# A change to a kernel

A Trainium2 kernel in Tile. Each change is traced through the code before it is run; then its result is given, and at the end why.

## The inputs

The reference program's inputs, by name, type and shape:

~~~text
x: float32 [2, 1024, 256]
ctx_1024: float32 [2, 64, 256]
mask_BxSxS2_bk1: bool [2, 1024, 64]
L0_attn_w_q: float32 [16, 256, 64]
L0_attn_w_k: float32 [16, 256, 64]
L0_attn_w_v: float32 [16, 256, 64]
L0_attn_w_o: float32 [1024, 256]
L0_xattn_W_kv: float32 [256, 512]
L0_xattn_b_kv: float32 [512]
L0_xattn_W_q: float32 [256, 256]
L0_xattn_b_q: float32 [256]
L0_xattn_W1: float32 [256, 1024]
L0_xattn_b1: float32 [1024]
L0_xattn_W2: float32 [1024, 256]
L0_xattn_b2: float32 [256]
L0_ffn_Wr: float32 [256, 8]
L0_ffn_br: float32 [8]
L0_ffn_W1: float32 [8, 256, 1024]
L0_ffn_b1: float32 [8, 1024]
L0_ffn_W2: float32 [8, 1024, 256]
L0_ffn_b2: float32 [8, 256]
L1_attn_W_qkv: float32 [256, 768]
L1_attn_b_qkv: float32 [768]
L1_attn_W_proj: float32 [256, 256]
L1_attn_b_proj: float32 [256]
L1_xattn_wq: float32 [256, 256]
L1_xattn_wk: float32 [256, 256]
L1_xattn_wv: float32 [256, 256]
L1_xattn_wo: float32 [256, 256]
L1_ffn_clip_x: float32 [1]
L1_ffn_clip_down: float32 [1]
L1_ffn_w_gate: float32 [704, 256]
L1_ffn_w_up: float32 [704, 256]
L1_ffn_w_down: float32 [256, 704]
~~~

## The kernel

This version passes the check below. Parts that the changes do not touch are left out, as marked.

~~~python
from contextlib import ExitStack
from itertools import islice
import concourse.bass as bass
import concourse.tile as tile
from concourse import mybir, bass_isa
from concourse.masks import make_identity
from concourse._compat import with_exitstack
F32 = mybir.dt.float32
BF16 = mybir.dt.bfloat16
U8 = mybir.dt.uint8
F32R = mybir.dt.float32r
I32 = mybir.dt.int32
AF = mybir.ActivationFunctionType
ALU = mybir.AluOpType
AX = mybir.AxisListType
P = 128
B, S, D = 2, 1024, 256
T = B * S
NG = 4
GT = T // NG
SK = 64
E = 8
# ... lines 23 to 25 left out
R_XK, R_XQ, R_XB1, R_MB1, R_LQ, R_LK = 0, 2, 4, 12, 76, 78
class Decoder:
# ... lines 28 to 32 left out
        self.xp = pool("x", 6)
# ... lines 34 to 37 left out
    def pool(self, name, bufs, **kw):
        return self.tc.tile_pool(name=name, bufs=bufs, reuse_waits="tile", **kw)
    def wide(self):
        return self.ps_s.tile([P, 2, 512], F32, tag="s", name="wide")
    def wides(self):
        return self.pool("ps_s", 2, space=bass.MemoryType.PSUM)
    def bank(self):
        return self.ps_t.tile([P, 512], F32, tag="t", name="bank")
# ... lines 46 to 61 left out
    def weight(self, src, parts, cols):
        w = self.wp.tile([P, 2048], F32, tag="w", name="w")
        v = w[:, : parts * cols].rearrange("p (a c) -> p a c", a=parts)
        if src is not None:
            self.nc.sync.dma_start(v, src)
        return v
# ... lines 68 to 76 left out
    def load_x(self):
        g = len(self.x)
        xg = self.xp.tile([P, 4, D], F32, tag="x", name="xg")
# ... lines 80 to 84 left out
    def constants(self):
# ... lines 86 to 94 left out
        for r, lo in ((R_LQ, 0), (R_LK, D)):
# ... lines 96 to 112 left out
        ps = self.bank()
        nc.tensor.transpose(ps[:, 0:P], rows, self.ident)
        self.cols = const.tile([P, P], F32, name="cols")
        nc.vector.tensor_copy(self.cols, ps[:, 0:P])
        ps = self.bank()
# ... lines 118 to 122 left out
    def transposed(self, xg):
        nc = self.nc
        xT = self.xp.tile([P, 2, GT], F32, tag="xT", name="xT", bufs=4)
# ... lines 126 to 133 left out
    def layernorm(self, r, by=None):
        x = self.xp.tile([P, 4, D], F32, tag="x", name="xg")
        self.normalise(x, r, range(4), by)
        return x
    def normalise(self, x, r, tiles, by=None):
        self.scaled(x, r, tiles, *self.moments(r, tiles), by)
    def moments(self, r, tiles):
        nc = self.nc
        n = len(tiles)
        mv = self.sm.tile([P, 4, 2], F32, tag="mv", name="mv")
        for k, i in enumerate(tiles):
            st = self.sm.tile([P, 6], F32, tag="st", name="st")
            nc.vector.bn_stats(st, r[:, i, :])
            nc.vector.bn_aggr(mv[:, k, :], st)
        ve = self.sm.tile([P, 4], F32, tag="ve", name="ve")
        nc.vector.tensor_scalar(ve[:, 0:n], mv[:, 0:n, 1], EPS, None, ALU.add)
        rstd = self.sm.tile([P, 4], F32, tag="rstd", name="rstd")
        nc.gpsimd.tensor_tensor(rstd[:, 0:n], ve[:, 0:n], self.nhalf[:, 0:n], ALU.pow)
        return mv, rstd
    def scaled(self, x, r, tiles, mv, rstd, by=None):
        nc = self.nc
        n = len(tiles)
        if by is nc.scalar:
            off = self.sm.tile([P, 4], F32, tag="off", name="off")
            nc.vector.scalar_tensor_tensor(
                off[:, 0:n], mv[:, 0:n, 0], -1.0, rstd[:, 0:n], ALU.mult, ALU.mult
            )
        for k, i in enumerate(tiles):
            if by is nc.scalar:
                nc.scalar.activation(
                    x[:, i, :], r[:, i, :], AF.Identity, bias=off[:, k : k + 1], scale=rstd[:, k : k + 1]
                )
            else:
                nc.vector.tensor_scalar(
                    x[:, i, :], r[:, i, :], mv[:, k, 0:1], rstd[:, k : k + 1], ALU.subtract, ALU.mult
                )
    def projected(self, aT, wo, nchunk, i0):
        ps = self.acc().rearrange("p (i d) -> p i d", i=2)
# ... lines 172 to 178 left out
    def l0_attn(self):
        nc, t = self.nc, self.t
        NP = 8
        self.load_x()
        self.load_x()
        xT = []
        with ExitStack() as s:
            pool = lambda n, k: s.enter_context(self.pool(n, k))
            qkp, pwp, pp, vp = pool("qk", 2), pool("wqkv", 1), pool("p", 2), pool("v", 2)
# ... lines 188 to 205 left out
            def project(u, k, blk):
                ps = self.bank()
                for c in range(2):
                    nc.tensor.matmul(
                        ps, lhsT=wqkv[u, k][:, c, :], rhs=xT[2 * (u // NP) + blk][:, c, :],
                        start=c == 0, stop=c == 1,
                    )
                if k == 0:
                    st = qs[u, blk] = qkp.tile([P, 2, 512], F32, tag="q", name="q", bufs=3)
                    self.evac(st[:, 0, :], ps, 0.125, by=nc.scalar)
                else:
                    if blk == 0:
                        ks[u] = qkp.tile([P, 3, 512], F32, tag="k", name="k")
                    st = ks[u]
                    self.evac(st[:, blk, :], ps, by=nc.scalar)
                if k == 0 or blk:
                    for h in range(2):
                        nc.sync.dma_start(st[own[1 - h], 1 + k, :], st[own[h], k, :])
            def values(u, part):
                if part == 0:
                    vals[u] = vp.tile([P, 8, P], F32, tag="v", name="v")
                ps = self.bank()[:, 0 : 2 * P].rearrange("p (k c) -> p k c", c=P)
                for k in range(2):
                    kt = 2 * part + k
                    for c in range(2):
                        nc.tensor.matmul(
                            ps[:, k, :], lhsT=xT[2 * (u // NP) + kt // 4][:, c, kt % 4 * P : (kt % 4 + 1) * P],
                            rhs=wqkv[u, 2][:, c, :], start=c == 0, stop=c == 1,
                        )
                self.evac(vals[u][:, 2 * part : 2 * part + 2, :], ps, by=nc.scalar)
            prob = {}
            def scores(n):
                if n >= steps:
                    return
                u, qt = divmod(n, 8)
                sc = [self.wide(), self.wide()]
# ... lines 242 to 252 left out
                sums = self.sm.tile([P, 2, 2], F32, tag="sums", name="sums")
# ... lines 254 to 259 left out
            def most(n, h):
                if n < steps:
                    sc, nm, _, _ = prob[n, h]
                    nc.vector.tensor_reduce(nm, sc, AX.XY, ALU.max, negate=True)
            def exponentials(n, h):
                if n < steps:
                    sc, nm, sums, p = prob[n, h]
# ... lines 267 to 270 left out
            def divided(n):
                if n < steps:
                    sums = prob[n, 0][2]
# ... lines 274 to 277 left out
            turned, blocks = {}, {}
            def turn(n, h):
                if not 0 <= n < steps:
                    return
                m, qt = divmod(n, 2)
# ... lines 283 to 287 left out
            def move(n):
                m, qt = divmod(n, 2)
                if qt == 0 or not 0 <= n < steps:
                    return
                to = turned[m] = tp.tile([P, 8, 4, P], F32, tag="turned", name="turned")
# ... lines 293 to 324 left out
            res, nxT = {}, [None] * NG
            def output(half, g, i):
# ... lines 327 to 342 left out
            moments = {}
# ... lines 344 to 346 left out
            def onward(g):
# ... lines 348 to 351 left out
            steps = B * NP * 8
            extra = {}
            def at(n, f, *args):
                extra.setdefault(n, []).append((f, args))
# ... lines 356 to 362 left out
            for u in range(B * NP):
                first = 8 * u
# ... lines 365 to 385 left out
            def others(n):
                for f, args in extra.pop(n, ()):
                    f(*args)
            engines = {
# ... lines 390 to 449 left out
        ps = self.bank()
# ... lines 451 to 464 left out
        ps = self.bank()
# ... lines 466 to 475 left out
    def x0_ask(self, g, xT):
        nc = self.nc
        x = self.xp.tile([P, 4, D], F32, tag="x", name="xg")
        qT = self.xqT[g] = x.rearrange("p a c -> p (a c)").rearrange("p (m q) -> p m q", m=2)
        for m in range(2):
            ps = self.bank()
            for c in range(2):
                nc.tensor.matmul(
                    ps, lhsT=self.xwq[:, c, m * P : (m + 1) * P], rhs=xT[:, c, :],
                    start=c == 0, stop=c == 1,
                )
            bias = self.cols[:, R_XQ + m : R_XQ + m + 1]
            if g == 0:
                nc.scalar.activation(qT[:, m, :], ps, AF.Identity, bias=bias)
            else:
                nc.vector.tensor_scalar(qT[:, m, :], ps, bias, None, ALU.add)
    def l0_xattn(self):
        nc, t = self.nc, self.t
        w1 = self.weight(t["L0_xattn_W1"].rearrange("(c p) o -> p c o", p=P), 2, 4 * D)
        w2 = self.weight(t["L0_xattn_W2"].rearrange("(f p) o -> p f o", p=P), 8, D)
        wr = self.gp.tile([P, 2, E], F32, name="wr")
        nc.sync.dma_start(wr, t["L0_ffn_Wr"].rearrange("(c p) e -> p c e", p=P))
        with ExitStack() as s:
            two = s.enter_context(self.pool("xa2", 2))
            kT, v, qT = self.xkT, self.xv, self.xqT
            prob, pT, oT, hT, res, xT = {}, {}, {}, {}, {}, {}
            def queries(g):
                if g >= NG:
# ... lines 504 to 508 left out
                if g:
                    self.x0_ask(g, self.xT[g])
            def softmax(g):
                if g >= NG:
                    return
                b = g // 2
                sc = self.acc() if g else self.bank()
                sc = sc[:, 0 : 4 * SK].rearrange("p (i k) -> p i k", k=SK)
                for i in range(4):
                    for c in range(2):
                        nc.tensor.matmul(
                            sc[:, i, :], lhsT=qT[g][:, c, i * P : (i + 1) * P],
# ... lines 521 to 524 left out
                nc.vector.tensor_reduce(nm, sc, AX.X, ALU.max, negate=True)
                p = prob[g] = two.tile(wide4, F32, tag="xp", name="xp")
                nc.vector.tensor_tensor(p, sc, nm.unsqueeze(2).to_broadcast(wide4), ALU.add)
                nc.scalar.activation(p, p, AF.Exp)
                sum_ = self.sm.tile([P, 4], F32, tag="sum4", name="sum4")
                nc.vector.tensor_reduce(sum_, p, AX.X, ALU.add)
# ... lines 531 to 533 left out
            def turn(g):
                if g >= NG:
                    return
                ps = self.bank()
                for i in range(4):
                    nc.tensor.transpose(ps[0:SK, i * P : (i + 1) * P], prob[g][:, i, :], self.ident)
                pT[g] = two.tile([SK, GT], F32, tag="xpT", name="xpT")
                self.evac(pT[g], ps[0:SK, :])
            def mix(g):
                if g >= NG:
                    return
                oT[g] = two.tile([P, 2, GT], F32, tag="xoT", name="xoT")
                for m in range(2):
                    ps = self.bank()
# ... lines 548 to 551 left out
            def up(g, f):
                if f == 0:
                    hT[g] = two.tile([P, 8, GT], F32, tag="xhT", name="xhT")
                ps = self.wide()
# ... lines 556 to 561 left out
                for k in range(2):
                    nc.scalar.activation(
                        hT[g][:, f + k, :], ps[:, k, :], AF.Gelu,
                        bias=self.cols[:, R_XB1 + f + k : R_XB1 + f + k + 1],
                    )
            def down(g, i):
                ps = self.bank()[:, 0:D]
# ... lines 569 to 574 left out
                if i == 3:
                    self.x[g] = self.layernorm(res[g])
            def onward(g):
                if g >= 0:
                    xT[g] = self.transposed(self.x[g])
            def logits(g):
                if g < 0:
                    return
                ps = self.bank()[:, 0 : 4 * E].rearrange("p (n e) -> p n e", e=E)
                for n in range(4):
                    for c in range(2):
                        nc.tensor.matmul(
                            ps[:, n, :], lhsT=xT[g][:, c, n * P : (n + 1) * P], rhs=wr[:, c, :],
# ... lines 588 to 596 left out
            steps = iter(())
            def some():
                for _ in range(3):
                    next(steps, None)
            with self.tc.manual_schedule(engines={mybir.EngineType.PE}):
# ... lines 602 to 608 left out
                for g in range(NG):
# ... lines 610 to 612 left out
                    onward(g - 1)
                    queries(g + 1)
                    some()
                    if g < 2:
                        self.ends[g]()
# ... lines 618 to 622 left out
                    if g > 0:
                        self.xT[g - 1] = xT[g - 1]
                    if g in (1, 2):
                        self.tokens(g - 1)
                    if g == 2:
                        self.rest = self.entmax(0)
                        steps = islice(self.rest, 4)
# ... lines 630 to 639 left out
            def last_onward():
                onward(NG - 1)
                self.xT[NG - 1] = xT[NG - 1]
            self.last_group = [last_onward, lambda: logits(NG - 1)]
    def entmax(self, b):
        nc = self.nc
        NT = T // P // B
        full, wide, PAD = [P, NT, E], [P, 2, NT, E], 4
# ... lines 648 to 650 left out
        sums = [tile_(f"es{k}", [P, 2, NT, PAD + E]) for k in range(3)]
        mean = tile_("emean", wide)
        tau, sum_ = tile_("etau", [P, NT]), tile_("esum", [P, NT])
        p = self.gates[b] = self.gp.tile(full, F32, name=f"gates{b}")
        if b == 0:
            self.inv = tile_("einv", wide)
# ... lines 657 to 660 left out
        for t in sums:
            nc.gpsimd.memset(t[:, :, :, 0:PAD], 0.0)
        at = lambda k, back=0: sums[k][:, :, :, PAD - back : PAD + E - back]
# ... lines 664 to 668 left out
        nc.vector.tensor_tensor(z, srt, srt[:, :, 0:1].to_broadcast(full), ALU.subtract)
# ... lines 670 to 678 left out
        nc.vector.tensor_tensor(u, u, q, ALU.subtract)
# ... lines 680 to 683 left out
        nc.vector.tensor_tensor(sq, m, sq, ALU.subtract)
        nc.vector.tensor_tensor(g, sq, z, ALU.is_gt)
        nc.vector.scalar_tensor_tensor(g, g, -4.0, sq, ALU.mult, ALU.add)
        nc.vector.tensor_reduce(tau, g, AX.X, ALU.max)
        yield
        nc.vector.tensor_tensor(u, xs, srt[:, :, 0:1].to_broadcast(full), ALU.subtract)
        nc.vector.tensor_tensor(u, u, tau.unsqueeze(2).to_broadcast(full), ALU.subtract)
        nc.vector.scalar_tensor_tensor(p, u, 0.0, u, ALU.max, ALU.mult)
        nc.vector.tensor_reduce(sum_, p, AX.X, ALU.add)
# ... lines 693 to 696 left out
    def left(self, engines, a11, a12, a21, a22, s):
        one, two = engines
        one.tensor_tensor(s[0], a21, a22, ALU.add)
        one.tensor_tensor(a21, a11, a21, ALU.subtract)
        two.tensor_tensor(s[1], s[0], a11, ALU.subtract)
        two.tensor_tensor(s[2], a12, s[1], ALU.subtract)
        return {1: a11, 2: a12, 3: s[2], 4: a22, 5: s[0], 6: s[1], 7: a21}
    def right(self, by, b11, b12, b21, b22, s):
        by.tensor_tensor(s[0], b12, b11, ALU.subtract)
        by.tensor_tensor(b12, b22, b12, ALU.subtract)
        by.tensor_tensor(s[1], b22, s[0], ALU.subtract)
        by.tensor_tensor(s[2], b21, s[1], ALU.subtract)
        return {1: b11, 2: b21, 3: b22, 4: s[2], 5: s[0], 6: s[1], 7: b12}
    def tokens(self, g):
        x, h = self.xT[g], GT // 2
        sums = self.xp.tile([P, 4, D], F32, tag="x", name="xg")
        self.halves[g] = self.right(
            self.nc.gpsimd, x[:, 0, 0:h], x[:, 0, h:GT], x[:, 1, 0:h], x[:, 1, h:GT],
            [sums[:, k, :] for k in range(3)],
        )
    def l0_ffn(self):
        nc, t = self.nc, self.t
        HT = GT // 2
        with ExitStack() as s:
            ready = self.prepare(s.enter_context(self.pool("prep", 1)))
            two = s.enter_context(self.pool("moe2", 2))
            one = s.enter_context(self.pool("moe1", 1))
            units = s.enter_context(self.pool("ps_u", 4, space=bass.MemoryType.PSUM))
            accs, w1, w2, up, down, act = {}, {}, {}, {}, {}, {}
            def load(e):
                w1[e] = self.weight(t["L0_ffn_W1"][e].rearrange("(c p) f -> p c f", p=P), 2, 4 * D)
                w2[e] = self.weight(t["L0_ffn_W2"][e].rearrange("(f p) d -> p f d", p=P), 8, D)
            def first(e):
                w, h = w1.pop(e), 2 * D
                sums = self.gp.tile([P, 3, h], F32, tag="w1s", name="w1s")
                up[e] = self.left(
                    (nc.gpsimd, nc.gpsimd), w[:, 0, 0:h], w[:, 1, 0:h], w[:, 0, h : 2 * h],
                    w[:, 1, h : 2 * h], [sums[:, k, :] for k in range(3)],
                )
            def second(e):
                w, h = w2.pop(e), D // 2
                sums = self.gp.tile([P, 3, 4, h], F32, tag="w2s", name="w2s")
                down[e] = self.right(
                    nc.gpsimd, w[:, 0:4, 0:h], w[:, 0:4, h:D], w[:, 4:8, 0:h], w[:, 4:8, h:D],
                    [sums[:, k] for k in range(3)],
                )
            def begin(b):
                gT = one.tile([E, S], F32, tag="gT", name="gT")
                for h in range(2):
                    ps = self.bank()
# ... lines 747 to 750 left out
                    self.evac(gT[:, h * GT : (h + 1) * GT], ps[0:E, :])
                    yield
                for h in range(2):
                    g = 2 * b + h
                    a = accs[g] = self.rp.tile([P, 4, D], F32, tag="r", name="r")
                    for i in range(0, 4, 2):
                        ps = self.bank().rearrange("p (i d) -> p i d", i=2)
# ... lines 758 to 767 left out
            def hidden(e, g):
                hT = two.tile([P, 8, GT], F32, name="mhT")
# ... lines 770 to 773 left out
                def relu(i, z, cols):
                    for m in range(2):
                        f = 4 * i + 2 * z + m
                        col = R_MB1 + e * 8 + f
                        nc.scalar.activation(
                            hT[:, f, cols], hT[:, f, cols], AF.Relu, bias=self.cols[:, col : col + 1]
                        )
                def product(z, k):
                    at = int(k in (2, 5, 3))
                    if k in (1, 2):
                        ps[z][at] = units.tile([P, 2, HT], F32, tag="u", name="unit")
# ... lines 785 to 791 left out
                    while late:
                        late.pop(0)()
# ... lines 794 to 799 left out
                    elif k == 7:
                        nc.scalar.copy(part(1, 1, z), v)
                        nc.vector.tensor_tensor(part(1, 1, z), c, part(1, 1, z), ALU.add)
                        late.append(lambda: relu(1, z, slice(HT, GT)))
                    elif k == 3:
                        nc.vector.tensor_tensor(part(0, 1, z), v, part(0, 1, z), ALU.add)
                        late.append(lambda: relu(0, z, slice(0, GT)))
                    elif k == 4:
                        for m in range(2):
                            f = 4 + 2 * z + m
                            col = R_MB1 + e * 8 + f
                            nc.vector.tensor_scalar(
                                hT[:, f, 0:HT], v[:, m, :], self.cols[:, col : col + 1], 0.0, ALU.add, ALU.max
                            )
                return product
            def sums(e, g):
                h = act.pop((e, g))
                s = one.tile([P, 3, 4, HT], F32, tag="hs", name="hs")
                engines = (nc.vector, nc.vector if (e, g) == steps[-1] else nc.gpsimd)
                return self.left(
                    engines, h[:, 0:4, 0:HT], h[:, 4:8, 0:HT], h[:, 0:4, HT:GT],
                    h[:, 4:8, HT:GT], [s[:, k] for k in range(3)],
                )
            def gather(e, g, h):
                ps = [None, None]
                def product(k):
                    at = int(k in (2, 5, 3))
                    if k in (1, 2):
                        ps[at] = self.bank() if at else self.acc()
# ... lines 829 to 836 left out
                    for m in range(2):
                        a = accs[g][:, 2 * i + m, d * P : (d + 1) * P]
# ... lines 839 to 847 left out
            steps = [(e, g) for e in range(E) for g in range(NG)]
            gates = self.entmax(1)
            load(0)
            first(0)
            second(0)
            nxT = [None] * NG
            def normed(g):
                self.x[g] = self.layernorm(accs[g])
            def turned(g):
                nxT[g] = self.transposed(self.x[g])
            engines = {mybir.EngineType.PE, mybir.EngineType.DVE, mybir.EngineType.Activation}
            with self.tc.manual_schedule(engines=engines):
                start = [begin(b) for b in range(B)]
                mixed = None
                for n in range(len(steps) + 1):
                    jobs = {}
                    for k in range(4):
                        if n == 3:
                            jobs[k] = lambda: next(start[1])
                    if n == 0:
                        jobs[5], jobs[8] = self.last_group
                        jobs[7] = lambda: [None for _ in self.rest]
                        for k in range(11, 15):
                            jobs[k] = lambda: next(start[0])
                    for k in {1: (4, 7, 10, 13), 2: (8, 12)}.get(n, ()):
                        jobs[k] = lambda: next(gates)
                    if n > 3:
                        jobs[14] = lambda: next(ready, None)
                    if n >= len(steps) - NG + 2:
# ... lines 877 to 882 stand in the diff
                        load(n // NG + 1)
                    for i, k in enumerate(order):
                        if isinstance(k, int):
                            if b:
                                b(k)
                        elif a:
                            a(*k)
                        if i in jobs:
                            jobs[i]()
                    if n == 0:
                        for _ in start[0]:
                            pass
                        self.tokens(2)
                        self.tokens(3)
                    if n == 2:
                        for _ in gates:
                            pass
                    if n % NG == NG - 1 and n // NG + 1 < E:
                        first(n // NG + 1)
                    if n % NG == 0 and 0 < n < len(steps):
                        second(n // NG)
                    if a:
# ... lines 905 to 920 stand in the diff
                nc.gpsimd.memset(f, 0.0)
                for a in range(k, 4, 2):
                    nc.gpsimd.memset(f[32 * a : 32 * a + 32, :], 1.0)
                pick.append(one.tile([P, P], F32R, name=f"pick{k}"))
# ... lines 925 to 949 stand in the diff
                    vals[b] = qkp.tile([P, 8, 288], F32, tag="v", name="v", bufs=2)
                    nc.gpsimd.memset(vals[b], 1.0)
                heads = vals[b][:, :, 0:272].rearrange("p k (h i) -> p k h i", i=17)
                ps = self.bank().rearrange("p (i c) -> p i c", c=D)
                for i in range(2):
                    kt = 2 * k + i
                    for c in range(2):
                        nc.tensor.matmul(
                            ps[:, i, :], lhsT=self.xT[2 * b + kt // 4][:, c, (kt % 4) * P : (kt % 4 + 1) * P],
                            rhs=w[:, c, 2 * D : 3 * D], start=c == 0, stop=c == 1,
                        )
                for i in range(2):
                    nc.vector.tensor_tensor(
                        heads[:, 2 * k + i, :, 0:16], ps[:, i, :].rearrange("p (h i) -> p h i", i=16),
                        self.lbv.rearrange("p (h i) -> p h i", i=16), ALU.add,
                    )
            stack = {}
            def stacks(b, jp, name):
                st = stack[b, jp, name] = stp.tile([P, S], F32R, tag=name, name=f"{name}st", bufs=4)
                for a in range(2):
                    at = 32 * (jp % 4) + 16 * a
                    by = nc.scalar if a and b == 0 and jp < 2 else nc.sync
                    for i, x in enumerate((0, 1, 0, 1) if name == "q" else (0, 0, 1, 1)):
                        by.dma_start(
                            st[64 * a + 16 * i : 64 * a + 16 * i + 16, :].bitcast(F32),
                            parts[name][x][at : at + 16, :],
# ... lines 976 to 982 stand in the diff
                qt, kb = divmod(u % 8, 2)
                b, quad, qb = steps[n]
                jp = 2 * quad + k
# ... lines 986 to 999 stand in the diff
                    )
            def shifts(n):
                if n >= len(steps):
                    return
                nm = self.sm.tile([P, 4, 4], F32, tag="nm8", name="nm8")
                nc.vector.tensor_tensor(nm, most[n][:, 0], most[n][:, 1], ALU.min)
                hi = self.sm.tile([P, 4, 4], F32R, tag="nmh", name="nmh")
                nc.vector.tensor_copy(hi, nm)
                nc.vector.tensor_copy(cz[:, :, :, 0], hi.bitcast(F32))
                nc.vector.tensor_tensor(cz[:, :, :, 1], nm, hi.bitcast(F32), ALU.subtract)
                ps = self.bank()
                for qt in range(4):
                    nc.tensor.transpose(
                        ps[:, qt * P : (qt + 1) * P], cz[:, qt].rearrange("p a c -> p (a c)"), self.ident
                    )
                shift[n] = stp.tile([P, 512], F32R, tag="c", name="c")
                self.evac(shift[n], ps)
            def products(n, kt):
                b, quad, qb = steps[n]
                ps = [self.wide(), self.wide()]
                for k in range(2):
                    q, keys = (stack[b, 2 * quad + k, name] for name in "qk")
                    for a in range(2):
                        rows = slice(64 * a, 64 * a + 64)
# ... lines 1024 to 1027 left out
                for k in range(2):
                    for a in range(2):
                        rows = slice(64 * a, 64 * a + 64)
# ... lines 1031 to 1034 left out
                slot = self.weight(None, 2, S)
# ... lines 1036 to 1041 left out
            def mix(n, kt, pT):
                b, quad, qb = steps[n]
                if kt == 0:
                    mixed[n] = self.acc()
                for a in range(4):
                    h, o = 4 * quad + a, 32 * a
# ... lines 1048 to 1051 left out
            raw, tok = {}, {}
            def taken(n):
                raw[n] = rawp.tile([P, 512], F32, tag="raw", name="raw")
                self.evac(raw[n], mixed.pop(n), by=nc.scalar)
            def quotient(n):
                b, quad, qb = steps[n]
                if quad == 0:
# ... lines 1059 to 1061 left out
                ps = self.bank().rearrange("p (t h i) -> p t h i", t=4, h=4)
                for qt in range(4):
                    nc.tensor.transpose(
                        ps[:, qt].rearrange("p h i -> p (h i)"), raw[n][:, qt * P : (qt + 1) * P], self.ident
# ... lines 1066 to 1068 left out
                nc.vector.tensor_tensor(
                    tok[b, qb][:, :, quad, :].rearrange("p t (h i) -> p t h i", i=16), ps[:, :, :, 0:16],
                    rz.unsqueeze(3).to_broadcast([P, 4, 4, 16]), ALU.mult,
                )
            aT, nxT = {}, [None] * NG
            def turned(g):
                a_tok = tok[g // 2, g % 2]
                aT[g] = self.weight(None, 2, GT)
                for c in range(2):
                    ps = self.bank()
# ... lines 1079 to 1084 left out
            def output(g):
                r = self.rp.tile([P, 4, D], F32, tag="r", name="r")
                nc.gpsimd.tensor_tensor(
                    r, self.x[g], self.lbp.unsqueeze(1).to_broadcast([P, 4, D]), ALU.add
                )
                for i in range(0, 4, 2):
                    ps = self.bank().rearrange("p (i d) -> p i d", i=2)
                    for k in range(2):
                        for c in range(2):
                            nc.tensor.matmul(
                                ps[:, k, :], lhsT=aT[g][:, c, (i + k) * P : (i + k + 1) * P],
                                rhs=wo[:, c, :], start=c == 0, stop=c == 1,
# ... lines 1097 to 1140 stand in the diff
                    now = products(*divmod(unit, 8)) if unit < last else None
                    maxima(2 * unit + 19)
                    if late:
                        mix(*late)
                    late = now
# ... lines 1146 to 1151 stand in the diff
        nc.vector.tensor_scalar(v, v, by, QMAX, ALU.mult, ALU.min)
        nc.vector.tensor_scalar(v, v, -QMAX - 1.0, MAGIC, ALU.max, ALU.add)
        tail.tensor_scalar(out, v, -MAGIC, 1.0, ALU.add, ALU.mult)
    def prepare(self, tmp):
        nc, t, late = self.nc, self.t, self.late
        H = 16
        self.lbv = late.tile([P, D], F32, name="lbv")
        nc.sync.dma_start(self.lbv, t["L1_attn_b_qkv"][2 * D : 3 * D].partition_broadcast(P))
        self.lbp = late.tile([P, D], F32, name="lbp")
        nc.sync.dma_start(self.lbp, t["L1_attn_b_proj"].partition_broadcast(P))
        mask = tmp.tile([P, T // P, SK], U8, name="mask")
        nc.sync.dma_start(mask, t["mask_BxSxS2_bk1"].rearrange("b (n p) k -> p (b n) k", p=P))
# ... lines 1164 to 1166 left out
        nc.vector.tensor_reduce(
            self.ofhead, self.ident.rearrange("p (h i) -> p h i", i=16), AX.X, ALU.add
# ... lines 1169 to 1171 left out
        for name in ("wq", "wo", "wk", "wv"):
            w = tmp.tile([P, 2, D], F32, tag="lxw", name="lxw")
            nc.sync.dma_start(w, t["L1_xattn_" + name].rearrange("(o p) d -> p o d", p=P))
            ps = self.bank()
# ... lines 1176 to 1187 left out
        ps = self.bank()
# ... lines 1189 to 1202 left out
        ps = self.bank()
# ... lines 1204 to 1212 left out
        for k in range(2):
            rows = slice(k * SK, (k + 1) * SK)
# ... lines 1215 to 1222 left out
        def scales(w, n, name):
            sc = late.tile([P, 2, n], F32, name=name)
            nc.vector.tensor_reduce(sc[:, 0, :], w, AX.X, ALU.max, apply_absolute_value=True)
            nc.vector.tensor_scalar(sc[:, 0, :], sc[:, 0, :], 1.0 / QMAX, None, ALU.mult)
            nc.vector.reciprocal(sc[:, 1, :], sc[:, 0, :])
            return sc[:, 0, :], sc[:, 1, :]
        def turned(out, ps_parts):
# ... lines 1230 to 1237 left out
        for name in ("w_gate", "w_up"):
            w = self.weight(None, NI, D)
# ... lines 1240 to 1243 left out
            sc, rc = scales(w, NI, f"sc_{name}")
# ... lines 1245 to 1251 left out
            for d in range(2):
                turned(wT[:, d, :], [(c * P, wq[:, c, d * P : (d + 1) * P]) for c in range(NI)])
                yield
            self.wgu.append((wT, sc))
        w = self.weight(None, 2, self.I)
# ... lines 1257 to 1264 left out
        for c in range(NI):
            n = P if c < NI - 1 else last
            turned(self.wdT[0:n, c, :], [(d * P, wq[:, d, c * P : c * P + n]) for d in range(2)])
# ... lines 1268 to 1271 left out
        ps = self.bank()
# ... lines 1273 to 1282 left out
    def l1_xattn(self):
        nc = self.nc
        H, NT = 16, T // P
        kblk = self.weight(None, 4, 512).rearrange("p (b m) (h k) -> p b m h k", b=B, k=SK)
        blk = [P, 8, SK]
        for b in range(B):
            for m in range(2):
                nc.vector.tensor_tensor(
                    kblk[:, b, m],
                    self.lxkT[:, m, b * SK : (b + 1) * SK].unsqueeze(1).to_broadcast(blk),
                    self.ofhead.unsqueeze(2).to_broadcast(blk), ALU.mult,
                )
        self.xm = self.late.tile([P, 2 * NG], F32, name="xm")
        with ExitStack() as s:
            pool = lambda n, k: s.enter_context(self.pool(n, k))
            qp, pp, ptp, op = pool("lxq", 2), pool("lxp", 4), pool("lxpT", 3), pool("lxo", 3)
            qT, prob, turned, tok, tokT, res, new = {}, {}, {}, {}, {}, {}, {}
            wide = [P, H, SK]
            def queries(g):
                qT[g] = qp.tile([P, 2, GT], F32, tag="lxqT", name="lxqT")
                for m in range(2):
                    ps = self.bank()
                    for c in range(2):
                        nc.tensor.matmul(
                            ps, lhsT=self.lxwqT[:, c, m * P : (m + 1) * P], rhs=self.xT[g][:, c, :],
# ... lines 1308 to 1310 left out
            def softmax(n):
# ... lines 1312 to 1314 left out
                p = pp.tile(wide, F32, tag="lxp", name="lxp")
                nc.gpsimd.memset(p, -1e10)
                ps = self.wide()
# ... lines 1318 to 1322 left out
                nc.vector.copy_predicated(
                    p, self.keep[:, n, :].unsqueeze(1).to_broadcast(wide),
# ... lines 1325 to 1327 left out
                nc.vector.tensor_reduce(nm, p, AX.X, ALU.max, negate=True)
                nc.gpsimd.tensor_tensor(p, p, nm.unsqueeze(2).to_broadcast(wide), ALU.add)
                nc.scalar.activation(p, p, AF.Exp)
                prob[n] = p
            def turn(n):
                p = prob.pop(n)
                turned[n] = ptp.tile([P, 8, P], F32, tag="lxpT", name="lxpT")
                for half in range(2):
                    ps = self.bank()
                    for k in range(4):
                        m = half * 4 + k
# ... lines 1339 to 1342 left out
                    self.evac(
                        turned[n][:, half * 4 : half * 4 + 4, :], ps.rearrange("p (k q) -> p k q", q=P),
                        by=nc.vector if half else nc.scalar,
                    )
            def mix(n):
# ... lines 1348 to 1350 left out
                for m in range(8):
                    nc.tensor.matmul(
                        ps[:, 2 * m : 2 * m + 2, :], lhsT=turned[n][:, m, :],
# ... lines 1354 to 1362 left out
            def back(n):
                if not 0 <= n < NT:
                    return
                ps = self.bank()
# ... lines 1367 to 1372 left out
            def output(n):
# ... lines 1374 to 1378 left out
                ps = self.bank()[:, 0:D]
# ... lines 1380 to 1384 left out
                if i == 2:
                    new[g] = self.xp.tile([P, 4, D], F32, tag="x", name="xg")
                tiles = {2: range(3), 3: range(3, 4)}.get(i)
                if tiles:
                    self.normalise(new[g], res[g], tiles)
                    k = 2 * g + i - 2
                    nc.vector.tensor_reduce(
                        self.xm[:, k : k + 1], new[g][:, tiles.start : tiles.stop, :], AX.XY, ALU.max,
                        apply_absolute_value=True,
                    )
                if i == 3:
                    self.x[g] = new[g]
            with self.tc.manual_schedule(engines={mybir.EngineType.PE}):
                queries(0)
# ... lines 1399 to 1404 stand in the diff
                    if n < NT:
                        turn(n)
                    output(n - 3)
                    back(n - 2)
                    mix(n - 1)
    I, NI = 704, 6
    def l1_ffn(self, out):
        nc = self.nc
        NI, last = self.NI, self.I - 5 * P
        rows = lambda c: P if c < NI - 1 else last
        (wgT, sg), (wuT, su) = self.wgu
        with ExitStack() as s:
            pool = lambda n, k: s.enter_context(self.pool(n, k))
            one, two = pool("lf1", 1), pool("lf2", 2)
            def whole_scale(parts, k, name):
                sc = one.tile([P, 4], F32, name=name)
                nc.vector.tensor_reduce(sc[:, 0:1], parts, AX.X, ALU.max)
                ps = self.bank()
                nc.tensor.transpose(ps[0:1, 0:P], sc[:, 0:1], self.ident)
                nc.vector.tensor_reduce(sc[0:1, 1:2], ps[0:1, 0:P], AX.X, ALU.max)
                nc.tensor.matmul(
                    ps[:, P : P + 1], lhsT=ones[0:1, :], rhs=sc[0:1, 1:2], start=True, stop=True
                )
                nc.vector.tensor_scalar(
                    sc[:, 2:3], ps[:, P : P + 1], self.sig[:, k : k + 1], 1.0 / QMAX, ALU.mult, ALU.mult
                )
                nc.vector.reciprocal(sc[:, 3:4], sc[:, 2:3])
                return sc[:, 2:3], sc[:, 3:4]
            magic = one.tile([P, 1], F32, name="magic")
            nc.gpsimd.memset(magic, MAGIC)
            ones = one.tile([1, P], F32, name="onesrow")
            nc.gpsimd.memset(ones, 1.0)
            h = one.tile([P, NI, T], F32, name="h")
            hm = one.tile([P, NI * NG], F32, name="hm")
            nc.gpsimd.memset(hm, 0.0)
            sx, rx = whole_scale(self.xm, 0, "wsx")
            for sc in (sg, su):
                nc.vector.tensor_scalar(sc, sc, sx, None, ALU.mult)
            def integers(out, v):
                nc.vector.tensor_scalar(out, v, MAGIC + QMAX, MAGIC, ALU.min, ALU.subtract)
                nc.vector.tensor_scalar(out, out, -QMAX - 1.0, None, ALU.max)
            def quantised(g):
                v = self.rp.tile([P, 4, D], F32, tag="r", name="r")
                xq = two.tile([P, 4, D], BF16, name="xq")
                for k in range(0, 4, 2):
                    i = slice(k, k + 2)
                    nc.scalar.activation(v[:, i, :], self.x[g][:, i, :], AF.Identity, bias=magic, scale=rx)
                    integers(xq[:, i, :], v[:, i, :])
                xqT = two.tile([P, 2, GT], BF16, name="xqT")
                for c in range(2):
# ... lines 1455 to 1459 left out
                    self.evac(xqT[:, c, :], ps[:, 0:GT])
                return xqT
            xqT = quantised(0)
            for g in range(NG):
                now = xqT
                for c in range(NI):
                    n = rows(c)
                    ps = self.wide()
                    for k, wT in enumerate((wgT, wuT)):
# ... lines 1469 to 1473 left out
                    sl = two.tile([P, GT], F32, name="sl", bufs=3)
# ... lines 1475 to 1477 left out
                    hv = h[0:n, c, g * GT : (g + 1) * GT]
# ... lines 1479 to 1481 left out
                    k = c * NG + g
                    nc.vector.tensor_reduce(
                        hm[0:n, k : k + 1], hv, AX.X, ALU.max, apply_absolute_value=True
                    )
                    if c == 2 and g + 1 < NG:
# ... lines 1487 to 1489 left out
            for g in range(NG):
                hq = self.weight(None, 1, 2048)[:, 0, :].bitcast(BF16)[:, 0 : NI * GT].rearrange(
                    "p (c q) -> p c q", c=NI
                )
                ps = [self.wide(), self.wide()]
                sums = [ps[i // 2][:, i % 2, 0:D] for i in range(4)]
                for c in range(NI):
                    n = rows(c)
                    hv = h[0:n, c, g * GT : (g + 1) * GT]
                    nc.scalar.activation(hv, hv, AF.Identity, bias=magic[0:n, :], scale=rh[0:n, :])
                    integers(hq[0:n, c, :], hv)
                    for i in range(4):
                        nc.tensor.matmul(
                            sums[i], lhsT=hq[0:n, c, i * P : (i + 1) * P], rhs=self.wdT[0:n, c, :],
# ... lines 1504 to 1506 left out
                for i in range(4):
                    nc.vector.tensor_tensor(r[:, i, :], sums[i], self.srow, ALU.mult)
                    by = nc.vector if g == NG - 1 else nc.gpsimd
                    by.tensor_tensor(r[:, i, :], r[:, i, :], self.x[g][:, i, :], ALU.add)
                self.store(out, g, self.layernorm(r, nc.scalar))
    def store(self, out, g, x):
        b, h = divmod(g, 2)
        self.nc.sync.dma_start(
            out[b, h * GT : (h + 1) * GT, :].rearrange("(i p) d -> p i d", p=P), x
        )
@with_exitstack
def kernel_body(ctx: ExitStack, tc: tile.TileContext, t, out):
# ... lines 1519 to 1523 left out
    d.wp = ctx.enter_context(d.pool("weights", 5))
# ... lines 1525 to 1535 left out
_INS = [
# ... lines 1537 to 1541 left out
    "L1_attn_W_qkv", "L1_attn_b_qkv", "L1_attn_W_proj", "L1_attn_b_proj",
# ... lines 1543 to 1545 left out
def kernel(**inputs):
# ... lines 1547 to 1557 left out
    out = nc.dram_tensor("out_0", (B, S, D), F32, kind="ExternalOutput").ap()
# ... lines 1559 to 1562 left out
~~~

## The check

Each version is built for the chip and then run in the instruction-level simulator with its race detector on. The run must end, and the outputs must be finite and agree with the reference within bounds. A version can fail by a data race, a semaphore race, a deadlock, NaN or inf, wrong values, a read of memory that it has not written, or a refusal by the build. The simulator fills memory that was never written with NaN and refuses most reads of bytes that still belong to an earlier tile. Tile gives a tile its slot at its first write; tiles of one tag take their slots in the order in which the code first writes them, while other ready work may be reordered; a deadlock over slots is found when the kernel is built. The race detector takes semaphore waits and drains, with what follows from them, as order. Queue order serves between TensorE's matmuls and transposes, except in the row-tile case below; on another engine it does not order a compute instruction's write after an earlier compute instruction's read, whatever the distance. It also counts as data races, when nothing orders them, two engines on one PSUM bank and 32-partition quadrant, reads included; two matmuls from different row tiles of one tiling mode into one bank and quadrant; and two Pool instructions in which different Q7 cores both read or both write the same 16 partitions, the cores being counted from each operand's start partition. A wait on an engine's compute instruction covers its earlier compute instructions. Most reads of SBUF or PSUM bytes last written under another tensor's name are refused, padding included.

## Change 1, to the kernel above

~~~diff
--- before.py
+++ after.py
@@ -877,6 +877,12 @@
                         g = n - (len(steps) - NG + 2)
                         if n < len(steps):
                             jobs[5], jobs[17] = (lambda: normed(g)), (lambda: turned(g))
+                    if n == len(steps) - 3:
+                        self.l1_load()
+                    if n == len(steps):
+                        for name in "kq":
+                            for blk in range(2):
+                                self.l1_project(0, 0, name, blk, nxT[blk])
                     a = hidden(*steps[n]) if n < len(steps) else None
                     b = gather(*steps[n - 1], mixed) if n else None
                     if n % NG == 1 and n // NG + 1 < E:
@@ -905,16 +911,46 @@
                         mixed = sums(*steps[n])
                 for _ in ready:
                     pass
-                for g in range(2, NG):
-                    normed(g)
-            self.xT, self.turned = nxT, turned
+            self.xT, self.turned, self.sums = nxT, turned, accs
+    def l1_load(self):
+        t = self.t
+        self.l1w = self.weight(t["L1_attn_W_qkv"].rearrange("(c p) o -> p c o", p=P), 2, 3 * D)
+        self.l1parts = {}
+    def l1_project(self, b, m, name, blk, xT):
+        nc, parts = self.nc, self.l1parts
+        lo, bias = (0, R_LQ) if name == "q" else (D, R_LK)
+        if blk == 0:
+            if b == m == 0:
+                parts[name] = [
+                    self.xp.tile([P, 4, D], F32, tag="x", name="xg").rearrange("p i d -> p (i d)"),
+                    self.xp.tile([P, 2, GT], F32, tag="xT", name="xT", bufs=4).rearrange("p c q -> p (c q)")
+                    if name == "q" else
+                    self.xp.tile([P, 4, D], F32, tag="x", name="xg").rearrange("p i d -> p (i d)"),
+                ]
+            else:
+                parts[name] = [
+                    self.l1qkp.tile([P, S], F32, tag=name + half, name=name + half) for half in "hl"
+                ]
+        cols = slice(blk * 512, (blk + 1) * 512)
+        ps = self.bank()
+        for c in range(2):
+            nc.tensor.matmul(
+                ps, lhsT=self.l1w[:, c, lo + m * P : lo + (m + 1) * P], rhs=xT[:, c, :],
+                start=c == 0, stop=c == 1,
+            )
+        x = self.wp.tile([P, 2 * S], F32, tag="w", name="w")[:, 0:512]
+        nc.scalar.activation(x, ps, AF.Identity, bias=self.cols[:, bias + m : bias + m + 1])
+        hi, rest = (p[:, cols] for p in parts[name])
+        nc.vector.tensor_scalar(hi.bitcast(I32), x.bitcast(I32), -4096, None, ALU.bitwise_and)
+        nc.gpsimd.tensor_tensor(rest, x, hi, ALU.subtract)
     def l1_attn(self):
         nc, t = self.nc, self.t
-        w = self.weight(t["L1_attn_W_qkv"].rearrange("(c p) o -> p c o", p=P), 2, 3 * D)
+        w, parts = self.l1w, self.l1parts
         wo = self.weight(t["L1_attn_W_proj"].rearrange("(c p) o -> p c o", p=P), 2, D)
         with ExitStack() as s:
             pool = lambda n, k: s.enter_context(self.pool(n, k))
-            one, qkp, stp, rawp = pool("la1", 1), pool("qk", 1), pool("st", 2), pool("raw", 1)
+            one, stp, qkp, rawp = pool("la1", 1), pool("st", 2), pool("qk", 1), pool("raw", 1)
+            self.l1qkp = qkp
             pick = []
             for k in range(2):
                 f = self.weight(None, 1, P)[:, 0, :]
@@ -925,25 +961,8 @@
                 nc.vector.tensor_copy(pick[k], f)
             cz = one.tile([P, 4, 4, 32], F32, name="cz")
             nc.gpsimd.memset(cz, 0.0)
-            parts = {}
             def project(b, m, name, blk):
-                lo, bias = (0, R_LQ) if name == "q" else (D, R_LK)
-                if blk == 0:
-                    parts[name] = [qkp.tile([P, S], F32, tag=name + half, name=name + half) for half in "hl"]
-                cols = slice(blk * 512, (blk + 1) * 512)
-                ps = self.bank()
-                for c in range(2):
-                    nc.tensor.matmul(
-                        ps, lhsT=w[:, c, lo + m * P : lo + (m + 1) * P],
-                        rhs=self.xT[2 * b + blk][:, c, :], start=c == 0, stop=c == 1,
-                    )
-                x = self.wp.tile([P, 2 * S], F32, tag="w", name="w")[:, 0:512]
-                nc.scalar.activation(
-                    x, ps, AF.Identity, bias=self.cols[:, bias + m : bias + m + 1]
-                )
-                hi, rest = (p[:, cols] for p in parts[name])
-                nc.vector.tensor_scalar(hi.bitcast(I32), x.bitcast(I32), -4096, None, ALU.bitwise_and)
-                nc.gpsimd.tensor_tensor(rest, x, hi, ALU.subtract)
+                self.l1_project(b, m, name, blk, self.xT[2 * b + blk])
             vals = {}
             def values(b, k):
                 if k == 0:
@@ -976,7 +995,7 @@
                         )
             steps = [(b, quad, qb) for b in range(B) for quad in range(4) for qb in range(2)]
             most, shift = {}, {}
-            def maxima(u):
+            def maxima(u, early=False):
                 if u >= 16 * len(steps):
                     return
                 n, k = u // 16, u % 16 // 8
@@ -986,14 +1005,19 @@
                 if u % 16 == 0:
                     most[n] = self.sm.tile([P, 2, 4, 4], F32, tag="most", name="most")
                 q0 = qb * 512 + qt * P
-                sc = [self.bank(), self.bank()]
+                both = self.wide() if early else None
+                sc = [both[:, a, :] if early else self.bank() for a in range(2)]
                 for a in range(2):
                     rows = slice(64 * a, 64 * a + 64)
                     nc.tensor.matmul(
                         sc[a], lhsT=stack[b, jp, "q"][rows, q0 : q0 + P],
                         rhs=stack[b, jp, "k"][rows, kb * 512 : (kb + 1) * 512], start=True, stop=True,
                     )
-                for a in range(2):
+                if early:
+                    nc.vector.tensor_reduce(
+                        most[n][:, kb, qt, k : k + 3 : 2], both, AX.X, ALU.max, negate=True
+                    )
+                for a in range(0 if early else 2):
                     h = 2 * a + k
                     nc.vector.tensor_reduce(
                         most[n][:, kb, qt, h : h + 1], sc[a], AX.X, ALU.max, negate=True
@@ -1097,44 +1121,60 @@
                             )
                     rv = r[:, i : i + 2, :]
                     nc.vector.tensor_tensor(rv, ps, rv, ALU.add)
-                self.x[g] = self.layernorm(r)
+                weigh(g, r)
+            sums = {}
+            def weigh(g, r=None):
+                r = self.sums[g] if r is None else r
+                sums[g] = r, self.moments(r, range(4))
+            def normed(g):
+                r, moments = sums.pop(g)
+                self.x[g] = self.xp.tile([P, 4, D], F32, tag="x", name="xg")
+                self.scaled(self.x[g], r, range(4), *moments)
             def onward(g):
                 nxT[g] = self.transposed(self.x[g])
-            extra = {-15: [(self.turned, (2,))], -14: [(self.turned, (3,))]}
+            extra = {}
             def at(unit, f, *args):
                 extra.setdefault(unit, []).append((f, args))
+            for g, unit in ((2, 11), (3, 19)):
+                for k, f in enumerate((weigh, normed, self.turned)):
+                    at(unit + k, f, g)
             last = 8 * len(steps)
             both = [(name, blk) for name in "qk" for blk in range(2)]
             for n, (b, quad, qb) in enumerate(steps):
                 first = 8 * n
                 if qb == 0:
                     for i, (name, blk) in enumerate(both):
-                        if quad % 2 == 0:
+                        if quad % 2 == 0 and n > 4:
                             at(first - 26 + i, project, b, quad // 2, name, blk)
-                    for i, name in enumerate("qk"):
+                    for i, name in enumerate("qk" if n else ()):
                         for k in range(2):
                             at(first - 20 + 2 * k + i, stacks, b, 2 * quad + k, name)
-                    if quad == 0:
+                    if quad == 0 and n:
                         for k in range(4):
                             at(first - 22 + k, values, b, k)
                 at(first - 1, shifts, n)
                 at(first + 8, taken, n)
                 at(first + 9, quotient, n)
-                if quad == 3:
+                if quad == 3 and n < len(steps) - 1:
                     g = 2 * b + qb
-                    at(first + 10, turned, g)
-                    at(first + 11, output, g)
-                    at(first + 15, onward, g)
+                    for k, f in ((10, turned), (11, output), (13, normed), (15, onward)):
+                        at(first + k, f, g)
             def others(unit):
                 for f, args in extra.pop(unit, ()):
                     f(*args)
-            with self.tc.manual_schedule(engines={mybir.EngineType.PE}):
-                for unit in range(-26, -9):
+            engines = {mybir.EngineType.PE, mybir.EngineType.DVE, mybir.EngineType.Activation}
+            with self.tc.manual_schedule(engines=engines):
+                for k in range(2):
+                    for name in "kq":
+                        stacks(0, k, name)
+                jobs = [lambda k=k: values(0, k) for k in range(4)]
+                jobs += [lambda a=a: project(0, 1, *a) for a in both]
+                for unit in range(-9, 0):
+                    maxima(2 * unit + 18, True)
+                    maxima(2 * unit + 19, True)
+                    if jobs:
+                        jobs.pop(0)()
                     others(unit)
-                for unit in range(-9, 0):
-                    maxima(2 * unit + 18)
-                    others(unit)
-                    maxima(2 * unit + 19)
                 late = None
                 for unit in range(last + 1):
                     maxima(2 * unit + 18)
@@ -1146,6 +1186,7 @@
                     others(unit)
                 for unit in sorted(extra):
                     others(unit)
+            self.ends = [lambda f=f: f(3) for f in (turned, output, normed, onward)]
             self.xT = nxT
     def rounded(self, out, v, by, tail):
         nc = self.nc
@@ -1399,6 +1440,8 @@
                 softmax(0)
                 softmax(1)
                 for n in range(NT + 3):
+                    if n < 4:
+                        self.ends[n]()
                     if n % 4 == 1 and n // 4 + 1 < NG:
                         queries(n // 4 + 1)
                     softmax(n + 2)
~~~

### Trace

1. The hunks in order, as facts only.
 - `l0_ffn` loop: at n = 29 `l1_load` takes one slot of tag "w" (5 bufs) and a sync DMA. At n = 32 there are four `l1_project` calls (k0, k1, q0, q1), using a bank, a "w" tile, three "x" tiles and one "xT" tile.
 - After the loop: `normed(2)` and `normed(3)` go, and `self.sums = accs` is kept.
 - `l1_load` and `l1_project`: `project` moves to methods, and `self.l1parts` is one dict keyed by name only.
 - `l1_attn` head: `wo` is loaded and the pools "st" and "qk" swap places.
 - `maxima`: an early form uses one `wide` and one reduction over [P, 2, 512].
 - `output`: it ends in `weigh`, and `normed` follows later. Groups 2 and 3 get weigh, normed and turned at units 11 to 13 and 19 to 21.
 - Schedule: for n = 0 the stacks and values leave `extra`. Projections stay only for n > 4. A `jobs` list of eight runs in units -9 to -1. PE, DVE and Activation are all manual.
 - Ends: group 3's four functions run in `l1_xattn` at n = 0 to 3.

2. Do the "x" and "xT" slots suffice at n = 32? `normed(0)` and `normed(1)` ran at n = 30 and 31, when g = n - 30 is 0 and 1. At n = 32 `hidden` is not called, so the four `halves` tiles are past their last reader. Live "x" tiles are x[0], x[1], k-hi, k-lo and q-hi, which is five of six. Live "xT" tiles are nxT[0], nxT[1] and q-lo, three of four. Group 2's norm takes the sixth "x" at unit 12. Group 3's, at unit 20, needs a release, and the m = 0 parts have no reader by then. The count closes.

3. Do the "w" slots suffice at n = 29? Expert 7 was loaded at n = 25 and holds two. Expert 6 is last read by `gather` of step 27, traced at n = 28. One more tile for `l1w` fits, unless `prepare` holds several; parts of its lines are left out, so nothing is claimed there.

4. Is the early `maxima` legal and equal? `both[:, a, :]` gives one full bank of 2 KiB per a, so the two row tiles (rows 0 to 63 and 64 to 127) write different banks. The Trainium skill's PSUM page asks exactly that engines and row tiles be kept apart by bank and quadrant. The reduction writes `most[n][:, kb, qt, k : k + 3 : 2]`: for k = 0 that is heads 0 and 2, for k = 1 heads 1 and 3, matching `h = 2 * a + k`. Units -9 to -1 give u = 0 to 17, steps n = 0 and 1, both quad 0, whose stacks (jp 0 and 1) are made before the loop. This is sound.

5. Are the m = 0 operands right for those first stacks? At n = 32 `b == m == 0` makes the parts, blk 0 fills columns 0 to 511 and blk 1 fills 512 to 1023. Both the xp rearrangement of [P, 4, 256] and that of [P, 2, 512] give [P, 1024]. The stack DMAs read rows `at : at + 16` under the same tile names. Nothing is missing here.

6. Which parts do the quad 1 stacks read? `at = 32 * (jp % 4) + 16 * a` places jp 0 to 3 in one 128-row part, so jp 2 and 3 of b = 0 belong to m = 0. Their calls come from n = 2, first = 16: `at(first - 20 + 2 * k + i, stacks, ...)` puts q of jp 2 at unit -4, k of jp 2 at -3, q of jp 3 at -2 and k of jp 3 at -1. In the version before, m = 1 was projected for n = 4 at first - 26 + i, units 6 to 9, well after these.

7. When is m = 1 projected now? `jobs` holds values(0, 0..3), then `project(0, 1, *a) for a in both`, with `both` = q0, q1, k0, k1. One job pops per unit, before `others(unit)`:
 - -9 to -6: values;
 - -5: project q, blk 0, which rebinds `parts["q"]` to new `l1qkp` tiles;
 - -4: project q, blk 1, then stacks(0, 2, "q");
 - -3: project k, blk 0, which rebinds `parts["k"]`, then stacks(0, 2, "k");
 - -2: project k, blk 1, then stacks(0, 3, "q");
 - -1: no job, then stacks(0, 3, "k").

8. What does stacks(0, 2, "q") read at -4? The dict has already been rebound, so it reads m = 1 rows, fully written by now. These are the queries of other heads, finite but wrong.

9. What does stacks(0, 2, "k") read at -3? Its DMA source is `parts[name][x][at : at + 16, :]`, all 1024 columns of the new kh and kl tiles. Only `cols` = 0 to 511 were written, by blk 0 in the same unit. Columns 512 to 1023 are written by the blk 1 job at -2, later in trace order. A dependency tracker sees a write after a read there and holds the write back, so no reordering can supply the data. These are the first "kh" and "kl" tiles of the "qk" pool, so that half is either never written or last written under another tensor's name. Both cases are a read of unwritten or foreign bytes.

10. Could a second holder of the m = 0 parts save it? `l1_attn` binds `parts = self.l1parts`, the same dict that `l1_project` assigns into, and `stacks` looks it up at call time. No copy of the old lists is printed.

11. The remaining places, briefly. `moments` goes through `self.sm` tags mv and rstd, with at most one pending per group between `weigh` and `normed`; the depth of `sm` is in left-out lines. `self.ends` runs `turned(3)` after the pools of `l1_attn` close and reads `tok`, whose allocation (1059 to 1061) is left out, so it stays open. `nxT[3]` is assigned in the list that became `self.xT`, before `queries(3)` at n = 9. Unit 13 writes xT[2] well before values(1, 0) at 64 - 22 = 42.

12. Ranking: the read at unit -3 is certain on every schedule and comes during the run. The wrong heads of step 8 would show only at the final comparison. No printed line shows a refusal or a slot cycle at the build. The forecast is that the run stops at the k stack of pair 2, on the half of the new k parts that is not yet written.

Verdict before the run: it reads memory that it has not written, or goes out of bounds (chance of passing: 4 in 100).

### Result

The version read memory that it had not written, or went out of bounds.

~~~text
RuntimeError: Attempt to read data for sbuf tensor kh_12155 (id: 1250) accessed memory that's potentially conflicting with
  - hs_11859 (line 817, id: 1224)
~~~

## Trying a fix

Step 9 found it: `kh_12155` (id 1250) is the m = 1 key part read at unit -3 before its second half is written; there the bytes still belong to `hs_11859` (id 1224, line 817). Quad 1's stacks must precede the rebinding, and "st" has four slots for each of the tags "q" and "k".

~~~diff
--- before.py
+++ after.py
@@ -1147,5 +1147,5 @@
                         if quad % 2 == 0 and n > 4:
                             at(first - 26 + i, project, b, quad // 2, name, blk)
-                    for i, name in enumerate("qk" if n else ()):
+                    for i, name in enumerate("qk" if n > 2 else ()):
                         for k in range(2):
                             at(first - 20 + 2 * k + i, stacks, b, 2 * quad + k, name)
@@ -1165,5 +1165,5 @@
             engines = {mybir.EngineType.PE, mybir.EngineType.DVE, mybir.EngineType.Activation}
             with self.tc.manual_schedule(engines=engines):
-                for k in range(2):
+                for k in range(4):
                     for name in "kq":
                         stacks(0, k, name)
~~~

All four pairs of quads 0 and 1 are stacked while the dict still holds the m = 0 parts, which also cures the wrong queries. Four tiles per tag fill the four slots and add no space; the next stack is at unit 12 as before. The early projections stay. The risk left is a hidden second fault: `tok` read by `self.ends` after its pool closes, or slots whose depths are left out. Chance of passing: 72 in 100.

The patched version passed the check.

The run confirms that stacking pairs 0 to 3 before the jobs closes the fault, though not on a chip, where it was not run. It cures: both DMA sources are the finished m = 0 parts. "Quad 1's stacks must precede the rebinding" is too strong; a lookup that still found the m = 0 lists would also do. Given up is the spread of those stacks over units -4 to -1. Projecting m = 1 only after unit -1 would also keep these stacks ahead of the rebinding, but it would give up the early projections.

## Why change 1 failed

The check's rule decides: most reads of SBUF bytes last written under another tensor's name are refused, and this stack DMA's read is one of them. A write later in program order cannot supply an earlier read. Before change 1 the order in the code was the protection, since m = 1 was projected only at units 6 to 9, after the quad 1 stacks. By the code, a chip would be harmed too (not run): stale key columns, and rows of other heads.

The trace in hindsight. The forecast was right. Steps 7 and 9 decided it, and the message settles step 9's choice between unwritten and foreign bytes as foreign. Step 8's second fault, m = 1 queries in the jp 2 and 3 stacks, is also gone from the patched version. The doubts left open in steps 3 and 11 (the `prepare` weights, the depth of `sm`, and `tok` after `l1_attn` closes) rested on left-out lines; the patch does not touch them and the patched version passes the check.

To carry over. When a producer moves ahead of consumers that look a buffer up by name at call time, list by unit each rebinding and each lookup, and check that every lookup still gets the intended generation, with all the columns it reads already written.
